# A change to a kernel

A Trainium2 kernel in Tile for eight cores. Each change is traced through the code before it is run; then its result is given, and at the end why.

## The inputs

From the reference program:

~~~python
kernel_name = 'mk_macaron_d1_jaxref_r8_190ac3'
~~~

The reference program's inputs, by name, type and shape, before any split over the cores:

~~~text
L0_attn_queries: bfloat16 [16, 256, 128]
L0_attn_keys: bfloat16 [1, 512, 128]
L0_attn_values: bfloat16 [1, 512, 128]
L0_attn_Wq_w: bfloat16 [128, 128]
L0_attn_Wq_b: bfloat16 [128]
L0_attn_Wk_w: bfloat16 [128, 128]
L0_attn_Wk_b: bfloat16 [128]
L0_attn_Wv_w: bfloat16 [128, 128]
L0_attn_Wv_b: bfloat16 [128]
L0_ffn_ln_scale: bfloat16 [128]
L0_ffn_ln_bias: bfloat16 [128]
L0_ffn_gate_w: bfloat16 [8, 128]
L0_ffn_Wg: bfloat16 [8, 128, 256]
L0_ffn_Wu: bfloat16 [8, 128, 256]
L0_ffn_Wd: bfloat16 [8, 256, 128]
L0_ffn_sWg: bfloat16 [128, 256]
L0_ffn_sWu: bfloat16 [128, 256]
L0_ffn_sWd: bfloat16 [256, 128]
~~~

## The kernel

This version passes the check below.

~~~python
import contextlib
import numpy as np
import ml_dtypes
import concourse.bass as bass
from concourse import mybir
F32 = mybir.dt.float32
BF16 = mybir.dt.bfloat16
ACT = mybir.ActivationFunctionType
OP = mybir.AluOpType
AX = mybir.AxisListType
ENG = mybir.EngineType
EPS = 1e-5
KSHIFT = 0.58
NE = 8
def input_shard_spec():
    return {"L0_attn_queries": (("core_a", "core_b", "hbm"), None, None)}
def _table_f32():
    p = np.arange(128)
    m = (p // 8) % 4
    t = np.zeros((128, 56), np.float32)
    for k in range(128):
        h = k // 8
        if m[k] % 2 == 1:
            t[k, h - 1] = 1.0 / 8
        else:
            t[k, 16 + h + 1] = 1.0 / 8
    for i in range(8):
        t[:, 48 + i] = ((p // 8) % 8 == i) * 8.0 ** -0.5
    t[:, 36] = m % 2 == 0
    t[:, 37] = m % 2 == 1
    t[:, 38:42] = -0.5
    return t
def kernel(tc, ins, outs):
    nc = tc.nc
    V, S, P, T = nc.vector, nc.scalar, nc.gpsimd, nc.tensor
    out = outs[0]
    x_d = ins["L0_attn_queries"]
    a_ = lambda n: ins["L0_attn_" + n]
    f_ = lambda n: ins["L0_ffn_" + n]
    with contextlib.ExitStack() as outer:
        cp = outer.enter_context(tc.sbuf_pool(name="const", bufs=1))
        inner = contextlib.ExitStack()
        def open_pools(tag):
            e = inner.enter_context
            return (e(tc.sbuf_pool(name="work" + tag, bufs=1)), e(tc.sbuf_pool(name="rot" + tag, bufs=4)),
                    e(tc.psum_pool(name="ps" + tag, bufs=2)), e(tc.psum_pool(name="sm" + tag, bufs=2)), e(tc.psum_pool(name="acc" + tag, bufs=2)))
        wp, rp, pp, sp, ap = open_pools("")
        def psw(dtype=F32):
            return pp.tile([128, 1024], dtype, name="pw", tag="pw")
        def pss(dtype=F32):
            return sp.tile([128, 512], dtype, name="psm", tag="psm")
        def new_acc():
            return ap.tile([128, 512], F32, name="acc", tag="acc")
        S.preload_act_table_set("natural_log_exp_and_others")
        x = cp.tile([128, 2, 2, 128], BF16, name="x")
        tab = cp.tile([128, 56], F32, name="tab")
        ident = cp.tile([128, 128], BF16, name="ident")
        tabd = nc.inline_tensor(_table_f32(), name="ktab")
        idd = nc.inline_tensor(np.eye(128).astype(ml_dtypes.bfloat16), name="kid")
        g8 = cp.tile([8, 128], BF16, name="g8")
        sc8 = cp.tile([8, 128], BF16, name="sc8")
        bi8 = cp.tile([8, 128], BF16, name="bi8")
        bcol = cp.tile([128, 2], BF16, name="bcol")
        bvr = cp.tile([1, 128], BF16, name="bvr")
        swg = cp.tile([128, 256], BF16, name="swg")
        swu = cp.tile([128, 256], BF16, name="swu")
        swd = cp.tile([128, 2, 128], BF16, name="swd")
        kv = cp.tile([128, 2, 4, 128], BF16, name="kv")
        wqkv = cp.tile([128, 3, 128], BF16, name="wqkv")
        xr = x_d.rearrange("b (p j) c -> b p (j c)", j=2)
        r1 = lambda a: a.rearrange("(o h) -> o h", o=1)
        ld = nc.sync.dma_start
        ld(x[:, 0].rearrange("p j c -> p (j c)"), xr[0])
        S.dma_start(ident[:], idd[:])
        ld(x[:, 1].rearrange("p j c -> p (j c)"), xr[1])
        S.dma_start(g8[:], f_("gate_w")[:, :])
        ld(sc8[:], r1(f_("ln_scale")).to_broadcast([8, 128]))
        ld(wqkv[:, 1], a_("Wk_w")[:, :])
        ld(bi8[:], r1(f_("ln_bias")).to_broadcast([8, 128]))
        ld(kv[:, 0], a_("keys")[0].rearrange("(p t) c -> p t c", t=4))
        ld(swg[:], f_("sWg")[:, :])
        P.dma_start(bcol[:, 1:2], a_("Wk_b").rearrange("(p o) -> p o", o=1))
        P.dma_start(wqkv[:, 0], a_("Wq_w")[:, :])
        P.dma_start(wqkv[:, 2], a_("Wv_w")[:, :])
        P.dma_start(kv[:, 1], a_("values")[0].rearrange("(p t) c -> p t c", t=4))
        P.dma_start(tab[:], tabd[:])
        P.dma_start(bcol[:, 0:1], a_("Wq_b").rearrange("(p o) -> p o", o=1))
        P.dma_start(bvr[:], r1(a_("Wv_b")))
        wg, wu, wd = [None] * NE, [None] * NE, [None] * NE
        def load_w(kind, e0):
            lst, key, shape = {"g": (wg, "Wg", [128, 2, 256]), "u": (wu, "Wu", [128, 2, 256]), "d": (wd, "Wd", [128, 2, 2, 128])}[kind]
            t = cp.tile(shape, BF16, name=f"w{kind}{e0}")
            pat = "e (p c) h -> p e c h" if kind == "d" else "e h i -> h e i"
            ld(t[:], f_(key)[e0:e0 + 2].rearrange(pat, c=2) if kind == "d" else f_(key)[e0:e0 + 2].rearrange(pat))
            for k in range(2):
                lst[e0 + k] = t[:, k]
        load_w("g", 0)
        load_w("g", 2)
        ld(swu[:], f_("sWu")[:, :])
        load_w("g", 4)
        load_w("u", 0)
        load_w("g", 6)
        ld(swd[:], f_("sWd").rearrange("(p c) h -> p c h", c=2))
        load_w("u", 2)
        load_w("d", 0)
        load_w("u", 4)
        load_w("d", 2)
        load_w("u", 6)
        load_w("d", 4)
        load_w("d", 6)
        wrep0 = cp.tile([128, 4, 4, 32], BF16, name="wrep0")
        wrep1 = [cp.tile([128, 2, 4, 32], BF16, name=f"wrep1{b}") for b in range(2)]
        va = cp.tile([128, 4, 4, 4, 32], BF16, name="va")
        ones = cp.tile([128, 128], BF16, name="ones")
        ones8 = cp.tile([8, 128], F32, name="ones8")
        V.memset(ones[:], 1.0)
        V.memset(ones8[:], 1.0)
        V.memset(wrep0[:].bitcast(F32), 0.0)
        def stats(src, nt, nm):
            st = wp.tile([128, nt, 6], F32, name=nm + "st")
            mv = wp.tile([128, nt, 2], F32, name=nm + "mv")
            for t in range(nt):
                V.bn_stats(st[:, t], src[:, t])
            for t in range(nt):
                V.bn_aggr(mv[:, t], st[:, t])
            return mv
        def prsqrt(var, nt, nm):
            a = wp.tile([128, nt], F32, name=nm + "a")
            r = wp.tile([128, nt], F32, name=nm + "r")
            V.tensor_scalar(a[:], var, EPS, None, OP.add)
            P.tensor_tensor(r[:], a[:], tab[:, 38:38 + nt], OP.pow)
            return r
        def normalize(src, mv, r, nt, nm):
            xf = wp.tile([128, nt, 128], BF16, name=nm + "xf")
            for t in range(nt):
                V.tensor_scalar(xf[:, t], src[:, t], mv[:, t, 0:1], r[:, t:t + 1], OP.subtract, OP.mult)
            return xf
        def transp(src, n, o, eng=None):
            ps = pss(BF16)
            for t in range(n):
                T.transpose(ps[:, t * 128:(t + 1) * 128], src[:, t], ident[:])
            (eng or V.tensor_copy)(o, ps[:, 0:n * 128])
        def logits(parts, r, nt, nm):
            ps = pss()
            for t in range(nt):
                srcT, o = parts[t]
                for k in range(2):
                    T.matmul(ps[:, t * 8:t * 8 + 8], srcT[:, o:o + 128], ghl[:, k],
                             start=(t == 0 and k == 0), stop=(k == 1), skip_group_check=True)
            B3 = [128, nt, 8]
            l = wp.tile(B3, F32, name=nm + "l")
            d = wp.tile(B3, F32, name=nm + "d")
            k = wp.tile(B3, F32, name=nm + "k")
            m8 = wp.tile(B3, F32, name=nm + "m8")
            for t in range(nt):
                V.scalar_tensor_tensor(l[:, t], ps[:, t * 8:t * 8 + 8], r[:, t:t + 1], cst[:], OP.mult, OP.add)
            for t in range(nt):
                V.max(m8[:, t], l[:, t])
            V.tensor_tensor(d[:], l[:], m8[:, :, 0:1].to_broadcast(B3), OP.subtract)
            V.tensor_tensor(k[:], l[:], m8[:, :, 1:2].to_broadcast(B3), OP.is_ge)
            return d, k
        def top2(dk, w, nt, nm, use_exp):
            d, k = dk
            B3 = [128, nt, 8]
            e = wp.tile(B3, F32, name=nm + "e")
            v = wp.tile(B3, F32, name=nm + "v")
            den = wp.tile([128, nt], F32, name=nm + "den")
            if use_exp:
                S.activation(e[:], d[:], ACT.Exp)
            else:
                th = wp.tile(B3, F32, name=nm + "th")
                S.activation(th[:], d[:], ACT.Tanh, scale=0.5)
                V.tensor_scalar(v[:], th[:], -1.0, 1.0, OP.mult, OP.add)
                V.reciprocal(v[:], v[:])
                V.scalar_tensor_tensor(e[:], th[:], 1.0, v[:], OP.add, OP.mult)
            V.tensor_tensor(k[:], k[:], e[:], OP.mult)
            V.scalar_tensor_tensor(v[:], e[:], EPS, k[:], OP.mult, OP.add)
            V.tensor_reduce(den[:], v[:], AX.X, OP.add)
            V.reciprocal(den[:], den[:])
            V.tensor_tensor(w[:, :, :, 0:8], k[:].unsqueeze(2).to_broadcast([128, nt, 4, 8]),
                            den[:].unsqueeze(2).unsqueeze(3).to_broadcast([128, nt, 4, 8]), OP.mult)
        def weight_rows(w, nt, nm):
            n = nt * 128
            ps2 = pss()
            for t in range(nt):
                T.matmul(ps2[:, t * 128:(t + 1) * 128], w[:, t].rearrange("p a b -> p (a b)"), ident[:],
                         start=(t == 0), stop=True, skip_group_check=True)
            wT = wp.tile([128, n], BF16, name=nm + "wT")
            V.tensor_copy(wT[:], ps2[:, 0:n])
            return wT
        def expert_inputs(wT, xfTs, nm, on_dve=()):
            n = wT.shape[1]
            m = n // len(xfTs)
            res = [[] for _ in xfTs]
            bcs = []
            for e in range(NE):
                bc = rp.tile([128, n], BF16, name="wbc", tag=f"wbc{n}", bufs=8 if n == 512 else 12)
                V.stream_shuffle(bc[:].bitcast(F32), wT[:].bitcast(F32), [e] * 32)
                bcs.append(bc)
                if on_dve:
                    xe = wp.tile([128, m], BF16, name=f"{nm}xe0{e}")
                    (V if e in on_dve else P).tensor_tensor(xe[:], xfTs[0], bc[:, 0:m], OP.mult)
                    res[0].append(xe)
            for i in range(1 if on_dve else 0, len(xfTs)):
                for e in range(NE):
                    xe = wp.tile([128, m], BF16, name=f"{nm}xe{i}{e}")
                    P.tensor_tensor(xe[:], xfTs[i], bcs[e][:, i * m:(i + 1) * m], OP.mult)
                    res[i].append(xe)
            return res
        class Ffn:
            def __init__(self, xfT, n, acc):
                self.xfT, self.n, self.acc = xfT, n, acc
                self.s, self.h, self.u, self.xs, self.first = {}, {}, {}, None, True
                self.units = [[-1]] + [[e] for e in range(NE)] if n == 256 else [[-1], [0, 1], [2, 3], [4, 5], [6, 7]]
                self.groups = [[0]] + [[i, i + 1] for i in range(1, len(self.units), 2)]
                self.ng, self.nu, self.nd = 0, 0, 0
            def w(self, e):
                return (swg, swu, swd) if e < 0 else (wg[e], wu[e], wd[e])
            def mm(self, ps, u, kind):
                n, first = self.n, True
                for k, e in enumerate(u):
                    wv = self.w(e)[kind][:, :].rearrange("p (i c) -> p c i", c=2)
                    src = self.xfT if (e < 0 or kind == 0) else self.xs[e][:]
                    for c in range(2):
                        o = (2 * k + c) * n
                        T.matmul(ps[:, o:o + n], wv[:, c], src, start=first, stop=True, skip_group_check=True)
                        first = False
                return len(u) * 2 * n
            def gate(self, tanh=False):
                us = self.groups[self.ng]
                self.ng += 1
                pg = psw()
                m = 0
                for z, i in enumerate(us):
                    m = z * 512 + self.mm(pg[:, z * 512:(z + 1) * 512], self.units[i], 0)
                s = rp.tile([128, 1024], BF16, name="silu", tag="silu", bufs=12)
                if tanh:
                    th = rp.tile([128, 1024], BF16, name="th", tag="th", bufs=3)
                    S.activation(th[:, 0:m], pg[:, 0:m], ACT.Tanh, scale=0.5)
                    for z in range(len(us)):
                        c = slice(z * 512, min(m, z * 512 + 512))
                        V.scalar_tensor_tensor(s[:, c], th[:, c], 1.0, pg[:, c], OP.add, OP.mult)
                else:
                    S.activation(s[:, 0:m], pg[:, 0:m], ACT.Silu)
                for z, i in enumerate(us):
                    self.s[i] = (s[:, z * 512:(z + 1) * 512], 0.5 if tanh else None)
            def pre_up(self):
                i = len(self.u)
                pu = pss()
                m = self.mm(pu, self.units[i], 1)
                u = rp.tile([128, 512], BF16, name="u", tag="u", bufs=9)
                V.tensor_copy(u[:, 0:m], pu[:, 0:m])
                self.u[i] = u
            def up(self):
                i = self.nu
                if i in self.u:
                    self.nu += 1
                    h = rp.tile([128, 512], BF16, name="h", tag="h", bufs=8)
                    m = len(self.units[i]) * 2 * self.n
                    V.tensor_tensor(h[:, 0:m], self.s[i][0][:, 0:m], self.u[i][:, 0:m], OP.mult)
                    self.h[i] = h
                    return
                self.nu += 1
                pu = pss()
                m = self.mm(pu, self.units[i], 1)
                h = rp.tile([128, 512], BF16, name="h", tag="h", bufs=8)
                s, sc = self.s[i]
                if sc is None:
                    V.tensor_tensor(h[:, 0:m], s[:, 0:m], pu[:, 0:m], OP.mult)
                else:
                    V.scalar_tensor_tensor(h[:, 0:m], s[:, 0:m], sc, pu[:, 0:m], OP.mult, OP.mult)
                self.h[i] = h
            def down(self):
                i = self.nd
                self.nd += 1
                u, h, n = self.units[i], self.h[i], self.n
                for k, e in enumerate(u):
                    D = self.w(e)[2]
                    for c in range(2):
                        for j in range(n // 128):
                            o = (2 * k + c) * n + j * 128
                            T.matmul(self.acc[:, j * 128:(j + 1) * 128], h[:, o:o + 128], D[:, c],
                                     start=self.first, stop=(e == NE - 1 and c == 1), skip_group_check=True)
                            self.first = False
            def ud(self):
                self.up()
                if self.nu >= 2:
                    self.down()
            def result(self, dst, res):
                V.scalar_tensor_tensor(dst, self.acc[:, 0:self.n].rearrange("p (j c) -> p j c", c=128), 0.5, res, OP.mult, OP.add)
        with tc.manual_schedule(engines={ENG.Activation}):
            rcp = wp.tile([128, 2, 4], F32, name="rcp")
            ghl = cp.tile([128, 2, 8], BF16, name="ghl")
            cst = cp.tile([128, 8], F32, name="cst")
            xfT0 = [wp.tile([128, 256], BF16, name=f"xfT0{b}") for b in range(2)]
            xraw = [wp.tile([128, 256], BF16, name=f"xraw{b}") for b in range(2)]
            st0 = wp.tile([128, 4, 6], F32, name="st0")
            mv0 = wp.tile([128, 4, 2], F32, name="mv0")
            for b in range(2):
                transp(x[:, b], 2, xraw[b][:], S.copy)
                for j in range(2):
                    V.bn_stats(st0[:, 2 * b + j], x[:, b, j])
            for t in range(4):
                V.bn_aggr(mv0[:, t], st0[:, t])
            V.tensor_scalar(rcp[:, 0], mv0[:, :, 1], EPS, None, OP.add)
            V.tensor_scalar(rcp[:, 1], mv0[:, :, 1], 1.0 + EPS, EPS * EPS, OP.mult, OP.add)
            S.activation(rcp[:], rcp[:], ACT.Ln)
            S.activation(rcp[:], rcp[:], ACT.Exp, scale=-0.5)
            gsr = cp.tile([8, 128], F32, name="gsr")
            gcr = cp.tile([8, 128], F32, name="gcr")
            gsc = cp.tile([8, 128], F32, name="gsc")
            gsum = cp.tile([8, 2], F32, name="gsum")
            ghr = cp.tile([8, 2, 128], BF16, name="ghr")
            dg = cp.tile([8, 8], F32, name="dg")
            V.scalar_tensor_tensor(gsr[:], g8[:], 1.0, sc8[:], OP.mult, OP.mult, accum_out=gsum[:, 0:1])
            V.scalar_tensor_tensor(gcr[:], gsum[:, 0:1].to_broadcast([8, 128]), -1.0 / 128, gsr[:], OP.mult, OP.add)
            xf = [normalize(x[:, 0], mv0[:, 0:2], rcp[:, 0, 0:2], 2, "l00"), None]
            V.tensor_copy(ghr[:, 0], gcr[:])
            V.scalar_tensor_tensor(gsc[:], g8[:], 1.0, bi8[:], OP.mult, OP.mult, accum_out=gsum[:, 1:2])
            V.tensor_tensor(ghr[:, 1], gcr[:], ghr[:, 0], OP.subtract)
            V.tensor_scalar(dg[:], ident[0:8, 0:8], gsum[:, 1:2], None, OP.mult)
            gp = pss(BF16)
            for k in range(2):
                T.transpose(gp[:, k * 8:k * 8 + 8], ghr[:, k], ident[0:8, 0:8])
            V.tensor_copy(ghl[:].rearrange("p a b -> p (a b)"), gp[:, 0:16])
            gp2 = pss()
            T.matmul(gp2[:, 0:8], ones8[:], dg[:], start=True, stop=True, skip_group_check=True)
            V.tensor_copy(cst[:], gp2[:, 0:8])
            dk = logits([(xraw[0], 0), (xraw[0], 128), (xraw[1], 0), (xraw[1], 128)], rcp[:, 1], 4, "r0")
            transp(xf[0], 2, xfT0[0][:])
            xf[1] = normalize(x[:, 1], mv0[:, 2:4], rcp[:, 0, 2:4], 2, "l01")
            top2(dk, wrep0, 4, "r0", True)
            S.preload_act_table(ACT.Silu)
            F = [Ffn(xfT0[b][:], 256, None) for b in range(2)]
            F[0].acc = new_acc()
            F[1].acc = new_acc()
            F[0].gate()
            F[0].gate()
            transp(xf[1], 2, xfT0[1][:])
            wT0 = weight_rows(wrep0, 4, "r0")
            F[0].xs, F[1].xs = expert_inputs(wT0, [xfT0[0][:], xfT0[1][:]], "a", on_dve=(0, 1, 3, 5, 7))
            F[0].ud()
            F[0].gate()
            F[0].ud()
            F[0].ud()
            F[0].gate()
            F[0].ud()
            F[0].ud()
            F[0].gate()
            F[0].ud()
            F[0].ud()
            F[1].gate()
            F[0].ud()
            F[1].gate()
            F[0].ud()
            F[0].down()
            wqkvT = wp.tile([128, 384], BF16, name="wqkvT")
            keysT = wp.tile([128, 512], BF16, name="keysT")
            valsT = wp.tile([128, 512], BF16, name="valsT")
            kT = wp.tile([128, 512], F32, name="kT")
            kmax = cp.tile([128, 1], F32, name="kmax")
            kof = cp.tile([128, 8], F32, name="kof")
            bqk = cp.tile([128, 2], F32, name="bqk")
            kTm = [cp.tile([128, 512], BF16, name=f"kTm{m}") for m in range(8)]
            V.tensor_copy(bqk[:], bcol[:])
            x1 = wp.tile([128, 4, 128], F32, name="x1")
            x1s = cp.tile([128, 4, 128], F32, name="x1s")
            x2 = cp.tile([128, 4, 128], F32, name="x2")
            okt = wp.tile([128, 64], BF16, name="okt")
            qT = [cp.tile([128, 256], BF16, name=f"qT{b}") for b in range(2)]
            xfT1 = [wp.tile([128, 256], BF16, name=f"xfT1{b}") for b in range(2)]
            xfT2 = [cp.tile([128, 256], BF16, name=f"xfT2{b}") for b in range(2)]
            def pre_attn(b):
                xv = x1[:, 2 * b:2 * b + 2]
                F[b].result(xv, x[:, b])
                mv = stats(xv, 2, f"l1{b}")
                r = prsqrt(mv[:, :, 1], 2, f"l1{b}")
                xf = normalize(xv, mv, r, 2, f"l1{b}")
                rr = wp.tile([128, 2, 2], F32, name=f"rr{b}")
                V.tensor_scalar(rr[:, :, 0], r[:], 1.0, None, OP.add)
                V.scalar_tensor_tensor(rr[:, :, 1], r[:], -1.0, mv[:, :, 0], OP.mult, OP.mult)
                for t in range(2):
                    P.tensor_scalar(x1s[:, 2 * b + t], xv[:, t], rr[:, t, 0:1], rr[:, t, 1:2], OP.mult, OP.add)
                yield
                transp(xf, 2, xfT1[b][:])
                yield
                qps = pss()
                T.matmul(qps[:, 0:256], wqkvT[:, 0:128], xfT1[b][:], start=True, stop=True)
                V.tensor_scalar(qT[b][:].rearrange("p (s j) -> p j s", j=2), qps[:, 0:256].rearrange("p (j s) -> p j s", j=2),
                                bqk[:, 0:1], 0.0, OP.add, OP.max)
                yield
            class Attn:
                def __init__(self, b, q0, n):
                    self.b, self.q0, self.n, self.acc = b, q0, n, None
                    w = 512 // n
                    self.steps = [(m + 4 * u, list(range(t, t + w))) for m in range(4) for t in range(0, 4, w) for u in range(2)]
                    self.p = {}
                def S(self, k):
                    mm, tl = self.steps[k]
                    n, q = self.n, qT[self.b]
                    ps = psw()
                    for i, t in enumerate(tl):
                        for s in range(2):
                            rs_ = slice(64 * s, 64 * s + 64)
                            o = s * 512 + i * n
                            T.matmul(ps[:, o:o + n], kTm[mm][rs_, t * 128:(t + 1) * 128], q[rs_, self.q0:self.q0 + n],
                                     start=(i == 0), stop=True, skip_group_check=True)
                    p = rp.tile([128, 2, 512], BF16, name="p", tag="p", bufs=8)
                    S.activation(p[:].rearrange("p a b -> p (a b)"), ps[:], ACT.Exp)
                    self.p[k] = p
                def av(self, k):
                    m, tl = self.steps[k - 1]
                    n = self.n
                    o = (m % 2) * n
                    for i, t in enumerate(tl):
                        for g in range(4):
                            T.matmul(self.acc[32 * g:32 * g + 32, o:o + n], va[:, t, g, m], self.p[k - 1 + g % 2][:, g // 2, i * n:(i + 1) * n],
                                     start=(m == 0 and t == 0), stop=(m >= 2 and t == 3), skip_group_check=True,
                                     tile_position=(0, 32 * g))
            def chain(b, j0, nj, acc, F2, check=True, nm="", use_exp=True):
                n = nj * 128
                nm = f"{nm}c{b}{j0}"
                ab = rp.tile([128, 512], F32, name="ab", tag="ab", bufs=2)
                V.tensor_copy(ab[:, 0:2 * n], acc[:, 0:2 * n])
                yield
                sps = pss()
                for j in range(nj):
                    T.matmul(sps[:, j * 16:(j + 1) * 16], ab[:, j * 128:(j + 1) * 128], tab[:, 0:16], start=(j == 0), stop=False, skip_group_check=True)
                    T.matmul(sps[:, j * 16:(j + 1) * 16], ab[:, n + j * 128:n + (j + 1) * 128], tab[:, 16:32], start=False, stop=True, skip_group_check=True)
                rs = rp.tile([128, 32], F32, name="rs", tag="rs", bufs=2)
                rb = rp.tile([128, 2, 16, 8], BF16, name="rb", tag="rb", bufs=2)
                V.reciprocal(rs[:, 0:nj * 16], sps[:, 0:nj * 16])
                V.tensor_copy(rb[:, 0:nj], rs[:, 0:nj * 16].rearrange("p (a b) -> p a b", a=nj).unsqueeze(3).to_broadcast([128, nj, 16, 8]))
                n1 = rp.tile([128, 256], F32, name="n1", tag="n1", bufs=2)
                P.tensor_scalar(n1[:, 0:n], ab[:, n:2 * n], tab[:, 37:38], 0.0, OP.mult, OP.add)
                V.scalar_tensor_tensor(n1[:, 0:n], ab[:, 0:n], tab[:, 36:37], n1[:, 0:n], OP.mult, OP.add)
                yield
                rps = pss()
                for j in range(nj):
                    T.matmul(rps[:, j * 128:(j + 1) * 128], rb[:, j].rearrange("p a b -> p (a b)"), ident[:], start=(j == 0), stop=True, skip_group_check=True)
                V.tensor_tensor(n1[:, 0:n], n1[:, 0:n], rps[:, 0:n], OP.mult)
                xv = x2[:, 2 * b + j0:2 * b + j0 + nj]
                V.tensor_tensor(xv, n1[:, 0:n].rearrange("p (j c) -> p j c", c=128), x1s[:, 2 * b + j0:2 * b + j0 + nj], OP.add)
                mv = stats(xv, nj, nm + "l")
                r = prsqrt(mv[:, :, 1], nj, nm + "l")
                xf = normalize(xv, mv, r, nj, nm + "l")
                vv = wp.tile([128, 2, nj], F32, name=nm + "vv")
                V.tensor_tensor(vv[:, 0], r[:], r[:], OP.mult)
                V.tensor_tensor(vv[:, 1], vv[:, 0], mv[:, :, 1], OP.mult)
                rt = prsqrt(vv[:, 1], nj, nm + "t")
                if check:
                    cl = rp.tile([128, 32], F32, name="cl", tag="cl", bufs=2)
                    V.tensor_scalar(cl[:, 0:nj * 16], rs[:, 0:nj * 16], 1e-30, 1e30, OP.max, OP.min)
                    o = (2 * b + j0) * 16
                    V.tensor_tensor(okt[:, o:o + nj * 16], cl[:, 0:nj * 16], rs[:, 0:nj * 16], OP.is_equal)
                yield
                xT = xfT2[b][:, j0 * 128:j0 * 128 + n]
                transp(xf, nj, xT)
                yield
                dk = logits([(xT, j * 128) for j in range(nj)], rt, nj, nm)
                yield
                w = wrep1[b][:, j0:j0 + nj]
                top2(dk, w, nj, nm, use_exp)
                yield
                wT = weight_rows(w, nj, nm)
                F2.xs = expert_inputs(wT, [xT], nm, on_dve=() if b == 0 else (0, 1, 2, 4, 6))[0]
                yield
            def nxt(g):
                if g is not None:
                    next(g, None)
            g0 = pre_attn(0)
            nxt(g0)
            F[1].gate()
            F[1].ud()
            transp(wqkv, 3, wqkvT[:], S.copy)
            transp(kv[:, 0], 4, keysT[:], S.copy)
            F[1].gate()
            kps = pss()
            T.matmul(kps[:], wqkvT[:, 128:256], keysT[:], start=True, stop=True)
            S.activation(kT[:], kps[:], ACT.Relu, bias=bqk[:, 1:2])
            V.tensor_reduce(kmax[:], kT[:], AX.X, OP.max)
            V.tensor_scalar(kof[:], tab[:, 48:56], kmax[:], -KSHIFT, OP.mult, OP.mult)
            for m in range(8):
                (V if m in (0, 4, 1, 5, 2) else P).tensor_scalar(kTm[m][:], kT[:], tab[:, 48 + m:49 + m], kof[:, m:m + 1], OP.mult, OP.add)
            F[1].gate()
            nxt(g0)
            S.preload_act_table(ACT.Exp)
            transp(kv[:, 1], 4, valsT[:], S.copy)
            nxt(g0)
            F[1].ud()
            V.memset(va[:].bitcast(F32), 0.0)
            for b in range(2):
                V.memset(wrep1[b][:].bitcast(F32), 0.0)
            vps = pss()
            for t in range(4):
                T.matmul(vps[:, t * 128:(t + 1) * 128], valsT[:, t * 128:(t + 1) * 128], wqkvT[:, 256:384], start=(t == 0), stop=False, skip_group_check=True)
            for t in range(4):
                T.matmul(vps[:, t * 128:(t + 1) * 128], ones[0:1, :], bvr[:], start=False, stop=True, skip_group_check=True)
            for m in range(4):
                o1 = 8 * (m ^ 1)
                P.memset(va[:, :, :, m, o1:o1 + 8], 1.0)
                V.tensor_scalar(va[:, :, :, m, 8 * m:8 * m + 8],
                                vps[:].rearrange("p (t g m d) -> p t g m d", t=4, g=4, m=4)[:, :, :, m, :], 0.0, None, OP.max)
            pieces = [Attn(0, 0, 256), Attn(1, 0, 256)]
            F2 = [Ffn(xfT2[b][:], 256, None) for b in range(2)]
            seq = [(i, k) for i, a in enumerate(pieces) for k in range(len(a.steps))]
            g1 = pre_attn(1)
            ch = [None] * 2
            def start_chain(i, use_exp=True):
                a = pieces[i]
                ch[i] = chain(a.b, a.q0 // 128, a.n // 128, a.acc, F2[i], use_exp=use_exp)
            plan = {}
            def at(n, *fs):
                plan.setdefault(n, []).extend(fs)
            def hi(g):
                with tc.high_priority():
                    nxt(g)
            for n in (0, 0, 1, 2, 3, 4, 5):
                at(n, F[1].ud)
            at(5, F[1].down, lambda: hi(g1), lambda: hi(g1), lambda: hi(g1))
            at(16, lambda: start_chain(0))
            for n in (16, 17, 18, 21, 22, 23, 24):
                at(n, lambda: nxt(ch[0]))
            for n in (25, 26, 27, 28, 28, 29, 30, 30, 31):
                at(n, F2[0].pre_up)
            pieces[0].acc = new_acc()
            pieces[0].S(0)
            pend = None
            for n, (i, k) in enumerate(seq):
                a = pieces[i]
                if a.acc is None:
                    a.acc = new_acc()
                if n + 1 < len(seq):
                    with tc.high_priority():
                        pieces[seq[n + 1][0]].S(seq[n + 1][1])
                if pend:
                    pend[0].av(pend[1])
                pend = (a, k) if k % 2 else None
                for f in plan.get(n, ()):
                    f()
            pend[0].av(pend[1])
            S.preload_act_table(ACT.Silu)
            y = [cp.tile([128, 2, 128], BF16, name=f"y{b}") for b in range(2)]
            every = [cp.tile([128, 8, 256], BF16, name=f"ev{b}") for b in range(2)]
            xres = [x2[:, 0:2], x2[:, 2:4]]
            start_chain(1, False)
            c1 = ch[1]
            for _ in range(4):
                hi(c1)
            F2[0].acc = new_acc()
            for _ in range(5):
                F2[0].gate()
            for _ in range(9):
                F2[0].ud()
            F2[0].down()
            F2[0].result(y[0][:], xres[0])
            F2[1].acc = new_acc()
            hi(c1)
            F2[1].gate()
            F2[1].gate()
            hi(c1)
            F2[1].gate()
            F2[1].gate()
            hi(c1)
            F2[1].gate()
            for _ in range(9):
                F2[1].ud()
            F2[1].down()
            F2[1].result(y[1][:], xres[1])
            fl = pss()
            T.matmul(fl[0:1, 0:64], ones[:, 0:1], okt[:], start=True, stop=True)
            flag = cp.tile([1, 1], mybir.dt.int32, name="flag")
            V.tensor_reduce(flag[:], fl[0:1, 0:64], AX.X, OP.min)
        inner.close()
        good = nc.values_load(flag[0:1, 0:1], min_val=0, max_val=128)
        with tc.If(good < 128, preferred_fallthrough_block=False):
            wp, rp, pp, sp, ap = open_pools("f")
            for b in range(2):
                acc = new_acc()
                first = True
                for h in range(16):
                    g, m = divmod(h, 4)
                    rs_ = slice(h // 8 * 64, h // 8 * 64 + 64)
                    for j in range(2):
                        ps = psw()
                        T.matmul(ps[:, 0:512], qT[b][rs_, j * 128:(j + 1) * 128], kTm[h % 8][rs_, :], start=True, stop=True)
                        mx = rp.tile([128, 1], F32, name="fmx", tag="fmx", bufs=2)
                        V.tensor_reduce(mx[:], ps[:, 0:512], AX.X, OP.max, negate=True)
                        p = rp.tile([128, 512], BF16, name="fp", tag="fp", bufs=3)
                        S.activation(p[:], ps[:, 0:512], ACT.Exp, bias=mx[:])
                        pt = pss(BF16)
                        for t in range(4):
                            T.transpose(pt[:, t * 128:(t + 1) * 128], p[:, t * 128:(t + 1) * 128], ident[:])
                        pT = rp.tile([128, 512], BF16, name="fpT", tag="fpT", bufs=3)
                        V.tensor_copy(pT[:], pt[:, 0:512])
                        o = (m % 2) * 256 + j * 128
                        for t in range(4):
                            T.matmul(acc[32 * g:32 * g + 32, o:o + 128], va[:, t, g, m], pT[:, t * 128:(t + 1) * 128],
                                     start=(m == 0 and j == 0 and t == 0), stop=(m >= 2 and t == 3), skip_group_check=True,
                                     tile_position=(0, 32 * g))
                R = Ffn(xfT2[b][:], 256, None)
                for _ in chain(b, 0, 2, acc, R, check=False, nm="f"):
                    pass
                R.acc = new_acc()
                for _ in range(5):
                    R.gate(True)
                    for _ in R.groups[R.ng - 1]:
                        R.ud()
                R.down()
                R.result(y[b][:], xres[b])
            inner.close()
        ov = out.rearrange("(r b) (p j) c -> b p r (j c)", b=2, j=2)
        with tc.collective(replica_groups=[list(range(8))], shared_outs=[e[:] for e in every], sems=2) as cc:
            for b in range(2):
                cc.remote_dma_broadcast_einops(every[b][:], y[b][:].rearrange("p t c -> p (t c)"), remote_sem=cc.sems[b], repeat="R p f -> S p R f")
            for b in range(2):
                cc.wait_inc(cc.sems[b], 16, acquire=[every[b][:]])
        for b in range(2):
            nc.sync.dma_start(ov[b], every[b][:])
~~~

## The check

Each version is built for the chip and then run in the instruction-level simulator with its race detector on. The run must end, and the outputs must be finite and agree with the reference within bounds. A version can fail by a data race, a semaphore race, a deadlock, NaN or inf, wrong values, a read of memory that it has not written, or a refusal by the build. The simulator fills memory that was never written with NaN and refuses most reads of bytes that still belong to an earlier tile. Tile gives a tile its slot at its first write; tiles of one tag take their slots in the order in which the code first writes them, while other ready work may be reordered; a deadlock over slots is found when the kernel is built.

## Change 1, to the kernel above

~~~diff
--- before.py
+++ after.py
@@ -108,14 +108,14 @@
         load_w("u", 6)
         load_w("d", 4)
         load_w("d", 6)
-        wrep0 = cp.tile([128, 4, 4, 32], BF16, name="wrep0")
-        wrep1 = [cp.tile([128, 2, 4, 32], BF16, name=f"wrep1{b}") for b in range(2)]
+        w0 = cp.tile([128, 4, 8], BF16, name="w0")
+        w1 = cp.tile([128, 4, 8], BF16, name="w1")
         va = cp.tile([128, 4, 4, 4, 32], BF16, name="va")
         ones = cp.tile([128, 128], BF16, name="ones")
         ones8 = cp.tile([8, 128], F32, name="ones8")
         V.memset(ones[:], 1.0)
         V.memset(ones8[:], 1.0)
-        V.memset(wrep0[:].bitcast(F32), 0.0)
+        V.memset(va[:].bitcast(F32), 0.0)
         def stats(src, nt, nm):
             st = wp.tile([128, nt, 6], F32, name=nm + "st")
             mv = wp.tile([128, nt, 2], F32, name=nm + "mv")
@@ -135,13 +135,13 @@
             for t in range(nt):
                 V.tensor_scalar(xf[:, t], src[:, t], mv[:, t, 0:1], r[:, t:t + 1], OP.subtract, OP.mult)
             return xf
-        def transp(src, n, o, eng=None):
-            ps = pss(BF16)
+        def transp(src, n, o, eng=None, bank=None):
+            ps = bank[:].bitcast(BF16) if bank is not None else pss(BF16)
             for t in range(n):
                 T.transpose(ps[:, t * 128:(t + 1) * 128], src[:, t], ident[:])
             (eng or V.tensor_copy)(o, ps[:, 0:n * 128])
-        def logits(parts, r, nt, nm):
-            ps = pss()
+        def logits(parts, r, nt, nm, bank=None):
+            ps = bank if bank is not None else pss()
             for t in range(nt):
                 srcT, o = parts[t]
                 for k in range(2):
@@ -177,38 +177,21 @@
             V.scalar_tensor_tensor(v[:], e[:], EPS, k[:], OP.mult, OP.add)
             V.tensor_reduce(den[:], v[:], AX.X, OP.add)
             V.reciprocal(den[:], den[:])
-            V.tensor_tensor(w[:, :, :, 0:8], k[:].unsqueeze(2).to_broadcast([128, nt, 4, 8]),
-                            den[:].unsqueeze(2).unsqueeze(3).to_broadcast([128, nt, 4, 8]), OP.mult)
-        def weight_rows(w, nt, nm):
-            n = nt * 128
-            ps2 = pss()
-            for t in range(nt):
-                T.matmul(ps2[:, t * 128:(t + 1) * 128], w[:, t].rearrange("p a b -> p (a b)"), ident[:],
-                         start=(t == 0), stop=True, skip_group_check=True)
-            wT = wp.tile([128, n], BF16, name=nm + "wT")
-            V.tensor_copy(wT[:], ps2[:, 0:n])
-            return wT
-        def expert_inputs(wT, xfTs, nm, on_dve=()):
-            n = wT.shape[1]
-            m = n // len(xfTs)
-            res = [[] for _ in xfTs]
-            bcs = []
-            for e in range(NE):
-                bc = rp.tile([128, n], BF16, name="wbc", tag=f"wbc{n}", bufs=8 if n == 512 else 12)
-                V.stream_shuffle(bc[:].bitcast(F32), wT[:].bitcast(F32), [e] * 32)
-                bcs.append(bc)
-                if on_dve:
-                    xe = wp.tile([128, m], BF16, name=f"{nm}xe0{e}")
-                    (V if e in on_dve else P).tensor_tensor(xe[:], xfTs[0], bc[:, 0:m], OP.mult)
-                    res[0].append(xe)
-            for i in range(1 if on_dve else 0, len(xfTs)):
-                for e in range(NE):
-                    xe = wp.tile([128, m], BF16, name=f"{nm}xe{i}{e}")
-                    P.tensor_tensor(xe[:], xfTs[i], bcs[e][:, i * m:(i + 1) * m], OP.mult)
-                    res[i].append(xe)
-            return res
+            V.tensor_tensor(w, k[:], den[:].unsqueeze(2).to_broadcast([128, nt, 8]), OP.mult)
+        def wbcast(w, es, ps):
+            nt = w.shape[1]
+            for k, e in enumerate(es):
+                for t in range(nt):
+                    o = (k * nt + t) * 128
+                    T.matmul(ps[:, o:o + 128], w[:, t, e:e + 1].to_broadcast([128, 128]), ident[:], start=(o % 512 == 0), stop=True, skip_group_check=True)
+        def expert_inputs(w, xfT, xe):
+            for e in range(0, NE, 2):
+                ps = pss()
+                wbcast(w, (e, e + 1), ps)
+                V.tensor_tensor(xe[:, e:e + 2], xfT.unsqueeze(1).to_broadcast([128, 2, 256]), ps[:].rearrange("p (e t) -> p e t", e=2), OP.mult)
         class Ffn:
-            def __init__(self, xfT, n, acc):
+            def __init__(self, xfT, n, acc, late=False):
+                self.late = late
                 self.xfT, self.n, self.acc = xfT, n, acc
                 self.s, self.h, self.u, self.xs, self.first = {}, {}, {}, None, True
                 self.units = [[-1]] + [[e] for e in range(NE)] if n == 256 else [[-1], [0, 1], [2, 3], [4, 5], [6, 7]]
@@ -220,7 +203,7 @@
                 n, first = self.n, True
                 for k, e in enumerate(u):
                     wv = self.w(e)[kind][:, :].rearrange("p (i c) -> p c i", c=2)
-                    src = self.xfT if (e < 0 or kind == 0) else self.xs[e][:]
+                    src = self.xfT if (e < 0 or kind == 0 or self.late) else self.xs[:, e]
                     for c in range(2):
                         o = (2 * k + c) * n
                         T.matmul(ps[:, o:o + n], wv[:, c], src, start=first, stop=True, skip_group_check=True)
@@ -255,7 +238,7 @@
                 i = self.nu
                 if i in self.u:
                     self.nu += 1
-                    h = rp.tile([128, 512], BF16, name="h", tag="h", bufs=8)
+                    h = rp.tile([128, 512], BF16, name="h", tag="h", bufs=10)
                     m = len(self.units[i]) * 2 * self.n
                     V.tensor_tensor(h[:, 0:m], self.s[i][0][:, 0:m], self.u[i][:, 0:m], OP.mult)
                     self.h[i] = h
@@ -263,13 +246,19 @@
                 self.nu += 1
                 pu = pss()
                 m = self.mm(pu, self.units[i], 1)
-                h = rp.tile([128, 512], BF16, name="h", tag="h", bufs=8)
+                h = rp.tile([128, 512], BF16, name="h", tag="h", bufs=10)
                 s, sc = self.s[i]
                 if sc is None:
                     V.tensor_tensor(h[:, 0:m], s[:, 0:m], pu[:, 0:m], OP.mult)
                 else:
                     V.scalar_tensor_tensor(h[:, 0:m], s[:, 0:m], sc, pu[:, 0:m], OP.mult, OP.mult)
                 self.h[i] = h
+            def weigh(self, i):
+                e = self.units[i][0]
+                h2 = rp.tile([128, 512], BF16, name="h2", tag="h2", bufs=8)
+                V.tensor_tensor(h2[:].rearrange("p (c t) -> p c t", c=2), self.h[i][:].rearrange("p (c t) -> p c t", c=2),
+                                self.wbc[:, e].unsqueeze(1).to_broadcast([128, 2, 256]), OP.mult)
+                self.h[i] = h2
             def down(self):
                 i = self.nd
                 self.nd += 1
@@ -329,7 +318,7 @@
             dk = logits([(xraw[0], 0), (xraw[0], 128), (xraw[1], 0), (xraw[1], 128)], rcp[:, 1], 4, "r0")
             transp(xf[0], 2, xfT0[0][:])
             xf[1] = normalize(x[:, 1], mv0[:, 2:4], rcp[:, 0, 2:4], 2, "l01")
-            top2(dk, wrep0, 4, "r0", True)
+            top2(dk, w0[:], 4, "r0", True)
             S.preload_act_table(ACT.Silu)
             F = [Ffn(xfT0[b][:], 256, None) for b in range(2)]
             F[0].acc = new_acc()
@@ -337,8 +326,9 @@
             F[0].gate()
             F[0].gate()
             transp(xf[1], 2, xfT0[1][:])
-            wT0 = weight_rows(wrep0, 4, "r0")
-            F[0].xs, F[1].xs = expert_inputs(wT0, [xfT0[0][:], xfT0[1][:]], "a", on_dve=(0, 1, 3, 5, 7))
+            xe0 = [wp.tile([128, 8, 256], BF16, name=f"xe0{b}") for b in range(2)]
+            F[0].xs, F[1].xs = xe0
+            expert_inputs(w0[:, 0:2], xfT0[0][:], xe0[0])
             F[0].ud()
             F[0].gate()
             F[0].ud()
@@ -354,6 +344,7 @@
             F[1].gate()
             F[0].ud()
             F[0].down()
+            expert_inputs(w0[:, 2:4], xfT0[1][:], xe0[1])
             wqkvT = wp.tile([128, 384], BF16, name="wqkvT")
             keysT = wp.tile([128, 512], BF16, name="keysT")
             valsT = wp.tile([128, 512], BF16, name="valsT")
@@ -382,9 +373,10 @@
                 for t in range(2):
                     P.tensor_scalar(x1s[:, 2 * b + t], xv[:, t], rr[:, t, 0:1], rr[:, t, 1:2], OP.mult, OP.add)
                 yield
-                transp(xf, 2, xfT1[b][:])
-                yield
-                qps = pss()
+                bank = F[b].acc
+                transp(xf, 2, xfT1[b][:], bank=bank)
+                yield
+                qps = bank
                 T.matmul(qps[:, 0:256], wqkvT[:, 0:128], xfT1[b][:], start=True, stop=True)
                 V.tensor_scalar(qT[b][:].rearrange("p (s j) -> p j s", j=2), qps[:, 0:256].rearrange("p (j s) -> p j s", j=2),
                                 bqk[:, 0:1], 0.0, OP.add, OP.max)
@@ -423,22 +415,20 @@
                 ab = rp.tile([128, 512], F32, name="ab", tag="ab", bufs=2)
                 V.tensor_copy(ab[:, 0:2 * n], acc[:, 0:2 * n])
                 yield
-                sps = pss()
+                sps = acc
                 for j in range(nj):
                     T.matmul(sps[:, j * 16:(j + 1) * 16], ab[:, j * 128:(j + 1) * 128], tab[:, 0:16], start=(j == 0), stop=False, skip_group_check=True)
                     T.matmul(sps[:, j * 16:(j + 1) * 16], ab[:, n + j * 128:n + (j + 1) * 128], tab[:, 16:32], start=False, stop=True, skip_group_check=True)
-                rs = rp.tile([128, 32], F32, name="rs", tag="rs", bufs=2)
-                rb = rp.tile([128, 2, 16, 8], BF16, name="rb", tag="rb", bufs=2)
-                V.reciprocal(rs[:, 0:nj * 16], sps[:, 0:nj * 16])
-                V.tensor_copy(rb[:, 0:nj], rs[:, 0:nj * 16].rearrange("p (a b) -> p a b", a=nj).unsqueeze(3).to_broadcast([128, nj, 16, 8]))
+                rs = rp.tile([128, 2, 16], BF16, name="rs", tag="rs", bufs=2)
+                with nc.allow_low_precision(reason="the reciprocals feed a bf16 matmul"):
+                    V.reciprocal(rs[:].rearrange("p a b -> p (a b)"), sps[:, 0:32])
                 n1 = rp.tile([128, 256], F32, name="n1", tag="n1", bufs=2)
                 P.tensor_scalar(n1[:, 0:n], ab[:, n:2 * n], tab[:, 37:38], 0.0, OP.mult, OP.add)
                 V.scalar_tensor_tensor(n1[:, 0:n], ab[:, 0:n], tab[:, 36:37], n1[:, 0:n], OP.mult, OP.add)
                 yield
-                rps = pss()
                 for j in range(nj):
-                    T.matmul(rps[:, j * 128:(j + 1) * 128], rb[:, j].rearrange("p a b -> p (a b)"), ident[:], start=(j == 0), stop=True, skip_group_check=True)
-                V.tensor_tensor(n1[:, 0:n], n1[:, 0:n], rps[:, 0:n], OP.mult)
+                    T.matmul(acc[:, j * 128:(j + 1) * 128], rs[:, j].unsqueeze(2).to_broadcast([128, 16, 8]), ident[:], start=(j == 0), stop=True, skip_group_check=True)
+                V.tensor_tensor(n1[:, 0:n], n1[:, 0:n], acc[:, 0:n], OP.mult)
                 xv = x2[:, 2 * b + j0:2 * b + j0 + nj]
                 V.tensor_tensor(xv, n1[:, 0:n].rearrange("p (j c) -> p j c", c=128), x1s[:, 2 * b + j0:2 * b + j0 + nj], OP.add)
                 mv = stats(xv, nj, nm + "l")
@@ -449,21 +439,28 @@
                 V.tensor_tensor(vv[:, 1], vv[:, 0], mv[:, :, 1], OP.mult)
                 rt = prsqrt(vv[:, 1], nj, nm + "t")
                 if check:
-                    cl = rp.tile([128, 32], F32, name="cl", tag="cl", bufs=2)
-                    V.tensor_scalar(cl[:, 0:nj * 16], rs[:, 0:nj * 16], 1e-30, 1e30, OP.max, OP.min)
-                    o = (2 * b + j0) * 16
-                    V.tensor_tensor(okt[:, o:o + nj * 16], cl[:, 0:nj * 16], rs[:, 0:nj * 16], OP.is_equal)
+                    cl = rp.tile([128, 32], BF16, name="cl", tag="cl", bufs=2)
+                    rf = rs[:].rearrange("p a b -> p (a b)")
+                    V.tensor_scalar(cl[:], rf, 1e-30, 1e30, OP.max, OP.min)
+                    V.tensor_tensor(okt[:, 32 * b:32 * b + 32], cl[:], rf, OP.is_equal)
                 yield
                 xT = xfT2[b][:, j0 * 128:j0 * 128 + n]
-                transp(xf, nj, xT)
-                yield
-                dk = logits([(xT, j * 128) for j in range(nj)], rt, nj, nm)
-                yield
-                w = wrep1[b][:, j0:j0 + nj]
+                transp(xf, nj, xT, bank=acc)
+                yield
+                dk = logits([(xT, j * 128) for j in range(nj)], rt, nj, nm, bank=acc)
+                yield
+                w = w1[:, 2 * b + j0:2 * b + j0 + nj]
                 top2(dk, w, nj, nm, use_exp)
                 yield
-                wT = weight_rows(w, nj, nm)
-                F2.xs = expert_inputs(wT, [xT], nm, on_dve=() if b == 0 else (0, 1, 2, 4, 6))[0]
+                if F2.late:
+                    F2.wbc = wp.tile([128, 8, 256], BF16, name=nm + "wbc")
+                    for e in range(0, NE, 4):
+                        ps = psw()
+                        wbcast(w, range(e, e + 4), ps)
+                        S.copy(F2.wbc[:, e:e + 4].rearrange("p a b -> p (a b)"), ps[:])
+                else:
+                    F2.xs = wp.tile([128, 8, 256], BF16, name=nm + "xe")
+                    expert_inputs(w, xT, F2.xs)
                 yield
             def nxt(g):
                 if g is not None:
@@ -488,9 +485,6 @@
             transp(kv[:, 1], 4, valsT[:], S.copy)
             nxt(g0)
             F[1].ud()
-            V.memset(va[:].bitcast(F32), 0.0)
-            for b in range(2):
-                V.memset(wrep1[b][:].bitcast(F32), 0.0)
             vps = pss()
             for t in range(4):
                 T.matmul(vps[:, t * 128:(t + 1) * 128], valsT[:, t * 128:(t + 1) * 128], wqkvT[:, 256:384], start=(t == 0), stop=False, skip_group_check=True)
@@ -502,7 +496,7 @@
                 V.tensor_scalar(va[:, :, :, m, 8 * m:8 * m + 8],
                                 vps[:].rearrange("p (t g m d) -> p t g m d", t=4, g=4, m=4)[:, :, :, m, :], 0.0, None, OP.max)
             pieces = [Attn(0, 0, 256), Attn(1, 0, 256)]
-            F2 = [Ffn(xfT2[b][:], 256, None) for b in range(2)]
+            F2 = [Ffn(xfT2[b][:], 256, None, late=(b == 1)) for b in range(2)]
             seq = [(i, k) for i, a in enumerate(pieces) for k in range(len(a.steps))]
             g1 = pre_attn(1)
             ch = [None] * 2
@@ -556,16 +550,17 @@
             F2[0].result(y[0][:], xres[0])
             F2[1].acc = new_acc()
             hi(c1)
-            F2[1].gate()
-            F2[1].gate()
+            for _ in range(5):
+                F2[1].gate()
             hi(c1)
-            F2[1].gate()
-            F2[1].gate()
+            F2[1].up()
+            F2[1].down()
+            for _ in range(8):
+                F2[1].up()
             hi(c1)
-            F2[1].gate()
-            for _ in range(9):
-                F2[1].ud()
-            F2[1].down()
+            for i in range(1, 9):
+                F2[1].weigh(i)
+                F2[1].down()
             F2[1].result(y[1][:], xres[1])
             fl = pss()
             T.matmul(fl[0:1, 0:64], ones[:, 0:1], okt[:], start=True, stop=True)
~~~

### Trace

1. Hunks in order.
   - `wrep0`, `wrep1` become `w0`, `w1` `[128,4,8]`. The `va` memset moves to the top.
   - `transp` and `logits` gain `bank=`.
   - `top2` writes `w` directly. `weight_rows` and the shuffles give way to `wbcast`; `expert_inputs` multiplies from PSUM into one `[128,8,256]` tile.
   - `Ffn` gains `late`, `weigh` and tag `h2` (8 slots). Tag `h` goes from 8 to 10.
   - The main body has two `expert_inputs` calls with `xe0`.
   - `pre_attn` reuses `F[b].acc`. `chain` reuses `acc`, with a bf16 `rs`, a bf16 `cl`, and `wbc` or `xs`.
   - The later memsets go. `F2[1]` is late, and its tail is reordered.

2. Does every `va` byte have a writer before it is read? `V.memset(va[:].bitcast(F32), 0.0)` covers the whole tile. The later `P.memset` and `V.tensor_scalar` writes overlap it, and Tile tracks them as WAW. `w0` is written in full by `top2(dk, w0[:], 4, ...)`. `w1[:, 0:2]` and `w1[:, 2:4]` are written by the two chains, each before its `wbcast`. The zero padding of `wrep` served only the shuffle, which is gone.

3. `wbcast` arithmetic. The matmul gives `lhsT.T @ ident`, so out[m, n] = w[n, t, e] for every m: token along the free axis, the same on all partitions. In `expert_inputs`, k=0,t=0 gives o=0, k=0,t=1 gives 128, and k=1 gives 256 and 384: 512 fp32, exactly one bank. Only o=0 has `start`, which clears the bank's bits; the other three columns find clear bits and overwrite, as the Trainium skill's PSUM page states. With four experts in `psw`, o runs 0..896 and `start` falls at 0 and 512, once per bank.

4. Are the zero-step stationary operands legal? `w[:, t, e:e+1].to_broadcast([128,128])` keeps partitions in dim 0 with an element step of 0. `rs[:, j].unsqueeze(2).to_broadcast([128,16,8])` has steps 1 and 0 within the partition and 128 columns. The Trainium skill's TensorE page allows fast weight load for column steps from -1,023 to 1,024, so 0 lies inside. Both operands are bf16, as is `ident`. Whether the builder takes a 3-D stationary view is not printed; the instruction's pattern has the dimensions for it. The value is rs[n, j, m//8], the same as the old `rb`.

5. DVE operands. `expert_inputs` reads `xfT` from SBUF and `ps` from PSUM: one PSUM input, shapes `[128,2,256]` on all three. `weigh` reads two SBUF tensors, both starting at partition 0. The bf16 `reciprocal` output lies in SBUF and is wrapped in `allow_low_precision`. `sps[:, 0:32]` is fully written because nj is 2.

6. Bank reuse in `pre_attn`. `F[b].result` reads `acc`, and only then do the transposes overwrite it through `bank[:].bitcast(BF16)`, `[128,1024]`, columns 0..255. Output and input are both bf16, pairs are aligned and the count is even. DVE copies them to `xfT1`; the q matmul reads `xfT1` and then writes `bank` with `start=True`. Same-tile tracking orders WAR between PE and DVE. Is the accumulator complete? `F[0].down` after the ninth `ud` finishes b=0. For b=1, two `ud` before the loop and seven in it make nine ups and eight downs, and `F[1].down` at n=5 precedes the three `hi(g1)`.

7. Bank reuse in `chain`. `ab` copies `acc[:, 0:512]`. The `sps` matmuls need `ab`, so they follow the read. `rs` reads columns 0..31, and the next matmuls need `rs`. `n1` reads 0..255; `transp` needs `xf`, derived from `n1`. `logits` needs `xT`: its start at t=0,k=0 clears the bits, (0,1) adds, (1,0) overwrites at columns 8..15, (1,1) adds. The transposes clear bits too and leave nothing that the start would not override. All columns read are written.

8. Could the two `acc` slots deadlock? First-write order: F[0], F[1], pieces[0], pieces[1], F2[0], F2[1]. pieces[0] takes F[0]'s slot after the third `nxt(g0)`, before the loop. pieces[1] is first written at n=18 and needs F[1]'s slot, last used at n=5. F2[0] needs chain 0's end of use, at n=22; its first `down` is after the loop. F2[1] needs a free slot; chain 1's last use is its `logits`, which is the first `hi(c1)` after `new_acc()`; `F2[1].down()` comes later. Each release depends only on earlier work.

9. Chain counts. Seven yields remain. For chain 0 they fall at 16, 17, 18, 21, 22, 23, 24, so `xs` exists before the `pre_up` at 25. For chain 1: four, then logits, top2 and `wbc`, seven in all. `wbc` is set before `weigh(1)`.

10. Activation order. Activation follows program order: five Silu for F2[1], Tanh from `top2`, then two `S.copy` from `psw`. `psw` tiles are first written in the same order, so each slot's reader comes before the next claimant. Nothing earlier on Activation waits for `wbc`.

11. Late FFN values. `up` forms silu·(W x) without the weight; the weight is per token, so multiplying h afterwards is the same product up to bf16 rounding. The h layout is (c, t) with c·256 + t, matched by `p (c t)`. Unit 0 (shared) goes down unweighted. Nine `h` fit in 10 slots, and eight `h2` in 8. `down` of units 1..8 reads `h2`; `stop` comes at e=7.

12. Slots and space. `silu` holds at most ten live tiles across F2[0] and F2[1], of 12. Per partition, the new xe/wbc tiles take 16 KiB and h/h2 add 10 KiB. Removed are about 16 KiB of xe and 14 KiB of wbc, plus `wrep` and wT, so use falls.

13. Fallback path. `R` has `late` False, so it takes `fc{b}0xe` from the reopened `wp`; `acc` and `R.acc` alternate over two slots. `okt` halves 0..31 and 32..63 are both written in the main path, as bf16 equality of a clamp that returns in-range values unchanged.

14. Weighing. No certain fault emerges. The riskiest new access is the reuse of the attention bank through `chain`, closed by the data chain from `V.tensor_copy(ab[:, 0:2 * n], acc[:, 0:2 * n])` onward and by tracking on one tile. A residual doubt is the builder's treatment of the broadcast stationary views and the fp32-to-bf16 bitcast. The forecast is a pass.

Verdict before the run: it passes the check (chance of passing: 85 in 100).

### Result

The version was refused by the build.

~~~text
AssertionError: matmul: the stationary operand (lhsT) lowers to [[32, 128], [1, 16], [0, 8]], which must be a [K, M] pattern with exactly one free dimension (got 3 dims including the partition dim); slice or rearrange lhsT so its free dims merge (the compiler back end: "RHS AP can only have one free dimension")
~~~

## Trying a fix

Step 4 of the trace left this open for `rs[:, j].unsqueeze(2).to_broadcast([128, 16, 8])`, and the build refuses it: 32 is the partition step of `rs`, and free dimensions [1, 16] and [0, 8] cannot merge. The materialised `rb`, dropped by the change, must return; `wbcast` has one zero-step free dimension.

~~~diff
--- before.py
+++ after.py
@@ -423,4 +423,6 @@
                 with nc.allow_low_precision(reason="the reciprocals feed a bf16 matmul"):
                     V.reciprocal(rs[:].rearrange("p a b -> p (a b)"), sps[:, 0:32])
+                rb = rp.tile([128, 2, 16, 8], BF16, name="rb", tag="rb", bufs=2)
+                V.tensor_copy(rb[:], rs[:].unsqueeze(3).to_broadcast([128, 2, 16, 8]))
                 n1 = rp.tile([128, 256], F32, name="n1", tag="n1", bufs=2)
                 P.tensor_scalar(n1[:, 0:n], ab[:, n:2 * n], tab[:, 37:38], 0.0, OP.mult, OP.add)
@@ -428,5 +430,5 @@
                 yield
                 for j in range(nj):
-                    T.matmul(acc[:, j * 128:(j + 1) * 128], rs[:, j].unsqueeze(2).to_broadcast([128, 16, 8]), ident[:], start=(j == 0), stop=True, skip_group_check=True)
+                    T.matmul(acc[:, j * 128:(j + 1) * 128], rb[:, j].rearrange("p a b -> p (a b)"), ident[:], start=(j == 0), stop=True, skip_group_check=True)
                 V.tensor_tensor(n1[:, 0:n], n1[:, 0:n], acc[:, 0:n], OP.mult)
                 xv = x2[:, 2 * b + j0:2 * b + j0 + nj]
~~~

`rb[:, j]` is contiguous, so its 16 by 8 elements merge into one free dimension of 128 with the same values as the refused view. Two `rb` slots add 1 KiB per partition, less than the change frees, and each chain writes one. The reused `acc` bank keeps its order through `rs` and `rb`. What remains is a fault in the later lines that the build had not reached, such as the late weighing or the fallback path; a pass is likely. Chance of passing: 85 in 100.

The patched version passed the check.

The run confirms that the stored `rb`, flattened to one free dimension, cures the build's refusal, and that the rest of the change passes the check; the patched version was not run on a chip. The patch gives up only the direct broadcast of `rs`, at the price of one `V.tensor_copy` per chain and two `rb` slots. `rs` and `cl` stay bf16, and no other printed operand needed the same repair.

## Why change 1 failed

The builder's assertion sets the rule: a stationary operand without `perf_mode=DoubleRow` is `[K, M]` with exactly one free dimension after merging. Two adjacent free dimensions, each of more than one element, merge only when the outer step equals the inner step times the inner count; for the broadcast of `rs` that would need 1 = 0 × 8. Before the change the eightfold repetition was stored in `rb`, whose steps 8 and 1 merge because 8 = 1 × 8.

On a chip. The build refuses this version, so no program exists and nothing reaches a chip.

The trace in hindsight. Step 4 went wrong. It reached the deciding operand and wrote its steps "1 and 0 within the partition", then closed on "the instruction's pattern has the dimensions for it", which speaks of the instruction and not of what the builder accepts; the step itself had noted that the builder's rule is not printed. The column-step range it cited from the Trainium skill's TensorE page is a condition for fast weight load on a single column step; it says nothing of a two-dimensional free pattern. The printed diff gave the hint: the removed line flattened `rb` with `rearrange("p a b -> p (a b)")`, and the removed `weight_rows` flattened `w[:, t]` the same way before its matmul, while the new line could not be flattened. Step 14 named the doubt but ranked it as residual; its other doubt, the fp32-to-bf16 bitcast, stands in the patched version, which passed.

Step 12's figures hold: two `xe0` tiles of 4 KiB, plus chain tiles of 4 KiB for xe and wbc, make 16 KiB, and the removed wbc slots were 8 × 1 KiB and 12 × 512 bytes, which is 14 KiB. Step 8 places the taking of F[0]'s slot by `pieces[0]` before the loop; its first write is the `av` at n=2, inside the loop and still after the third `nxt(g0)`, so that step's conclusion is not affected.

To carry over. When a change feeds a broadcast view straight into a matmul as the stationary operand, write out its step and count pairs and test that the free dimensions merge into one; a step-1 dimension followed by a step-0 repeat does not merge.
